# A change to a kernel

A Trainium2 kernel in raw Bass. Each change is traced through the code before it is run; then its result is given, and at the end why.

## The inputs

From the reference program:

~~~python
kernel_name = 'mk_gnn_preln_d1_gnn_r64_054b67'
_drawn_inputs = setup_inputs
def setup_inputs(seed: int=0):
    np.random.seed(seed)
    _w = jnp.asarray
    def _rec_inputs():
        import jax
        import jax.numpy as jnp
        _gk = jax.random.key(seed)
        x = -0.0005207 + 1.001 * jax.random.normal(jax.random.fold_in(_gk, 1), (100000, 128), jnp.float32)
        src = jax.random.randint(jax.random.fold_in(_gk, 2), (25000,), 0, 100000, jnp.int32)
        dst = jnp.minimum((100000 * jax.random.uniform(jax.random.fold_in(_gk, 3), (25000,)) ** 2.0).astype(jnp.int32), 99999)
        _o = jnp.argsort(dst, stable=True)
        src = src[_o]
        dst = dst[_o]
        edge_type_50 = jax.random.randint(jax.random.fold_in(_gk, 12), (25000,), 0, 50, jnp.int32)
        return (x, src, dst, edge_type_50)
    x, src, dst, edge_type_50 = _rec_inputs()
    def _L0_gnn_setup():
        import jax, jax.numpy as jnp
        import numpy as np
        N_ENT = 256
        N_REL = 50
        D = 128
        B = 4
        E = 4096
        key = jax.random.key(seed)
        k1, k2, k3, k4, k5, k6 = jax.random.split(key, 6)
        x = jax.random.normal(k1, (N_ENT, D), dtype=jnp.float32)
        bases = jax.random.normal(k2, (B, D, D), dtype=jnp.float32) * 0.05
        comps = jax.random.normal(k3, (N_REL, B), dtype=jnp.float32)
        alpha = jax.random.normal(k4, (N_REL, 1), dtype=jnp.float32)
        edge_index = jax.random.randint(k5, (2, E), 0, N_ENT, dtype=jnp.int64)
        edge_type = jax.random.randint(k6, (E,), 0, N_REL, dtype=jnp.int64)
        return {'x': x, 'bases': bases, 'comps': comps, 'alpha': alpha, 'edge_index': edge_index, 'edge_type': edge_type}
    _L0_gnn_all = _L0_gnn_setup()
    _L0_gnn_in = {k: v for k, v in _L0_gnn_all.items() if k in ('bases', 'comps', 'alpha')}
    del _L0_gnn_all
    return {'x': x, 'src': src, 'dst': dst, 'edge_type_50': edge_type_50, 'L0_gnn_bases': _L0_gnn_in['bases'], 'L0_gnn_comps': _L0_gnn_in['comps'], 'L0_gnn_alpha': _L0_gnn_in['alpha']}
def setup_inputs(seed=0):
    import zlib
    import numpy as np
    out = dict(_drawn_inputs(seed))
    spreads = {}
    factors = {}
    for name, (base, spread) in spreads.items():
        noise = np.random.default_rng([zlib.crc32(name.encode()), seed]).standard_normal(out[name].shape)
        drawn = base * np.exp(spread * noise) if base else spread * noise
        out[name] = jnp.asarray(drawn.astype(out[name].dtype))
    for name, factor in factors.items():
        out[name] = (out[name] * factor).astype(out[name].dtype)
    return out
~~~

## The kernel

This version passes the check below. Parts that the changes do not touch are left out, as marked.

~~~python
from contextlib import ExitStack
import concourse.bass as bass
from concourse import mybir
ALU = mybir.AluOpType
# ... lines 5 to 10 stand in the diff
EPS = 1e-5
def padded_rows(nodes):
    return -(-(nodes + GROUP * P + 1) // P) * P
def build(nc, x, src, dst, edge_type, bases, comps, alpha, out):
    N, D = x.shape
    E = src.shape[0]
    R, B = comps.shape
    TILES = -(-E // P)
    GROUPS = TILES // GROUP
    HALF = TILES // 2
    assert D == P and TILES == GROUPS * GROUP and TILES == 2 * HALF and HALF <= P and GROUPS % 2 == 1
    LAST_ROWS = E // P - HALF
    LAST_EDGES = E % P
    LAST_GROUP = E - (GROUPS - 1) * GROUP * P
    SPARE = N
    PAD_NODE = N + GROUP * P
    CHUNKS = 7
    CH = -(-(PAD_NODE // P + 1) // CHUNKS)
# ... lines 29 to 54 stand in the diff
        iota_h = sb("iota_h", [P, HI], F16)
# ... lines 56 to 94 stand in the diff
        sums = gathered
        pst = ctx.enter_context(nc.psum_tensor("pst", [P, 8, BANK], F32))
        copied = sem("copied")
        tables_loaded = sem("tables_loaded")
        padded = sem("padded")
        weights_loaded = sem("weights_loaded")
        iota_ready = sem("iota_ready")
        ident_ready = sem("ident_ready")
        ident_cleared = sem("ident_cleared")
        dve_step = sem("dve_step")
        table_float = sem("table_float")
        table_turned = sem("table_turned")
        idx_ready = sem("idx_ready")
        hot_ready = sem("hot_ready")
        hot_used = sem("hot_used")
# ... lines 110 to 126 stand in the diff
        norm_ready = sem("norm_ready")
        h_ready = sem("h_ready")
# ... lines 129 to 134 left out
        message_ready = sem("message_ready")
# ... lines 136 to 138 left out
        scatter_idx_ready = sem("scatter_idx_ready")
        sums_ps = sem("sums_ps")
# ... lines 141 to 155 stand in the diff
            def load_table(slot, array):
                sp.dma_start(table_i[:, slot, :], array[0:HALF * P].rearrange("(t p) -> t p", p=P)) \
                    .then_inc(tables_loaded, 16)
                full = (HALF + LAST_ROWS) * P
                sp.dma_start(table_i[0:LAST_ROWS, slot + 1, :],
# ... lines 161 to 181 stand in the diff
                    sp.wait_ge(same_ready, GROUP * (i - 1))
                n = LAST_GROUP if last else GROUP * P
                sp.dma_start(src_row[:, b, 0:n],
                             src[bass.ds(i * (GROUP * P), n)].rearrange("(o e) -> o e", o=1).to_broadcast([P, n])) \
# ... lines 186 to 197 stand in the diff
            pool.wait_ge(ident_cleared, 2)
            pool.affine_select(out=ident[:], in_=ident[:], compare_op=ALU.not_equal, fill=1.0, base=0,
                               pattern=[[-1, P]], channel_multiplier=1).then_inc(ident_ready, 1)
            pool.affine_select(out=later[:, 0:P], in_=later[:, 0:P], compare_op=ALU.is_ge, fill=0.0, base=0,
                               pattern=[[1, P]], channel_multiplier=-1).then_inc(ident_ready, 1)
            pool.wait_ge(idx_ready, 1)
            def gather_rows(i, b):
                if not (isinstance(i, int) and i < 2):
                    pool.wait_ge(rows_kept, i - 1)
                pool.tensor_copy(gather_idx[:, b, :], dst_i[:, bass.ds(i * GROUP, GROUP)]).then_inc(idx_staged, 1)
                pool.wait_ge(idx_staged, i + 1)
                pool.sem_inc(pool_turn)
                for j in range(GROUP):
                    pool.indirect_dma_start(gathered[:, b, j, :], None, x,
# ... lines 212 to 236 stand in the diff
                if not (isinstance(i, int) and i == 0):
                    pool.wait_ge(scattered, 16 * GROUP * i)
                pool.sem_inc(pool_turn)
                for j in range(GROUP):
# ... lines 241 to 247 stand in the diff
            def step(ins):
                steps[0] += 1
                ins.then_inc(dve_step, 1)
# ... lines 251 to 271 stand in the diff
                                   spare[:].rearrange("p (g j) -> p g j", g=1).to_broadcast([P, GROUPS, GROUP]),
                                   ALU.subtract))
            dve.nop().then_inc(idx_ready, 1)
            def hots(i, b):
                if not (isinstance(i, int) and i < 2):
                    dve.wait_ge(hot_used, GROUP * (i - 1))
                for j in range(GROUP):
# ... lines 279 to 281 left out
                    dve.tensor_scalar(hi_hot[:, b, j, :], iota_h[:], hi_f[:, bass.ds(t, 1)], None,
                                      ALU.is_equal).then_inc(hot_ready, 1)
            groups(hots, dve)
            dve.wait_ge(hot_used, TILES)
            dve.tensor_copy(degree[:, 0:BANK], pst[:, 0, :]).then_inc(degree_copied, 1)
            dve.tensor_copy(degree[:, BANK:HI], pst[:, 1, 0:HI - BANK]).then_inc(degree_copied, 1)
            for c in range(CHUNKS):
# ... lines 289 to 313 stand in the diff
                    t = i * GROUP + j
                    last = dve.bn_stats(stats[:, bass.ds(t, 1), :].rearrange("p a s -> p (a s)"),
                                        rows[:, bass.ds(t, 1), :].rearrange("p a d -> p (a d)"))
                last.then_inc(stats_ready, 1)
            groups(row_stats, dve)
            dve.wait_ge(stats_ready, GROUPS)
# ... lines 320 to 322 left out
            step(dve.tensor_tensor(var[:], spread0, spread1, ALU.add))
            step(dve.scalar_tensor_tensor(out=var[:], in0=gap[:], scalar=D / 4, in1=var[:], op0=ALU.mult,
                                          op1=ALU.add))
            step(dve.tensor_tensor(shift[:], mean0, mean1, ALU.add))
            dve.nop().then_inc(root_in, 1)
            dve.wait_ge(root_done, 1)
            step(dve.reciprocal(rstd[:], rstd[:]))
# ... lines 330 to 347 stand in the diff
                for j in range(GROUP):
                    t = i * GROUP + j
                    u = pst[:, 4 + j, :].rearrange("p (b f) -> p b f", b=B)
                    c = coef[:, bass.ds(t, 1), :].rearrange("p a b -> p (a b)")
                    dve.wait_ge(first_part, t + 1)
                    dve.scalar_tensor_tensor(out=part_sum[:, b, j, :], in0=u[:, 1, :], scalar=c[:, 1:2],
                                             in1=part_sum[:, b, j, :], op0=ALU.mult, op1=ALU.add) \
                        .then_inc(second_part, 1)
                for j in range(GROUP):
                    t = i * GROUP + j
                    u = pst[:, 4 + j, :].rearrange("p (b f) -> p b f", b=B)
                    c = coef[:, bass.ds(t, 1), :].rearrange("p a b -> p (a b)")
                    dve.wait_ge(second_part, t + 1)
                    dve.scalar_tensor_tensor(out=part_sum[:, b, j, :], in0=u[:, 2, :], scalar=c[:, 2:3],
                                             in1=part_sum[:, b, j, :], op0=ALU.mult, op1=ALU.add) \
                        .then_inc(third_part, 1)
                for j in range(GROUP):
                    t = i * GROUP + j
                    u = pst[:, 4 + j, :].rearrange("p (b f) -> p b f", b=B)
                    c = coef[:, bass.ds(t, 1), :].rearrange("p a b -> p (a b)")
                    dve.wait_ge(third_part, t + 1)
                    dve.scalar_tensor_tensor(out=rows[:, bass.ds(t, 1), :].rearrange("p a d -> p (a d)"),
# ... lines 370 to 383 stand in the diff
                    dve.wait_ge(sums_ps, i - 1)
                    dve.wait_ge(scattered, 16 * GROUP * (i - 1))
                for j in range(GROUP):
                    t = i * GROUP + j
                    w = (GROUP - j) * P
                    dve.scalar_tensor_tensor(out=same[:, b, j, 0:w], in0=src_row[:, b, j * P:],
                                             scalar=src_f[:, bass.ds(t, 1)], in1=later[:, 0:w],
                                             op0=ALU.is_equal, op1=ALU.mult,
                                             accum_out=copies[:, b, j:j + 1]).then_inc(same_ready, 1)
                dve.wait_ge(same_ready, GROUP * (i + 1))
                dve.scalar_tensor_tensor(out=keep[:, b, :], in0=copies[:, b, :], scalar=1.0,
                                         in1=src_less_spare[:, bass.ds(i * GROUP, GROUP)], op0=ALU.is_equal,
                                         op1=ALU.mult).then_inc(keep_ready, 1)
# ... lines 397 to 437 stand in the diff
                for j in range(GROUP):
                    t = i * GROUP + j
                    last = act.activation(h[:, b, j, :], rows[:, bass.ds(t, 1), :].rearrange("p a d -> p (a d)"),
                                          ACT.Relu, bias=shift[:, bass.ds(t, 1)], scale=rstd[:, bass.ds(t, 1)])
                last.then_inc(h_ready, 1)
# ... lines 443 to 448 left out
            def first(i, b, j):
                t = i * GROUP + j
                act.wait_ge(product_ready, t + 1)
                if not (isinstance(i, int) and i < 2):
                    act.wait_ge(message_ready, GROUP * (i - 1))
                act.activation(part_sum[:, b, j, :], pst[:, 4 + j, 0:D], ACT.Copy,
                               scale=coef[:, bass.ds(t, 1), :].rearrange("p a b -> p (a b)")[:, 0:1]) \
                    .then_inc(first_part, 1)
            act.wait_ge(norm_ready, 2)
# ... lines 458 to 460 left out
            def transform(i, b):
                first(i, b, 0)
                first(i, b, 1)
                if not (isinstance(i, int) and i + 1 >= GROUPS):
                    keep_turned(i + 1, 1 - b)
                if not (isinstance(i, int) and i + 2 >= GROUPS):
# ... lines 467 to 483 stand in the diff
            pe.wait_ge(table_float, 1)
            for k in range(4):
                last = pe.transpose(pst[:, 2, k * HALF:(k + 1) * HALF], table_f[:, k, :], ident[0:HALF, 0:HALF])
            last.then_inc(table_turned, 1)
            def histogram(i, b):
                for j in range(GROUP):
                    t = i * GROUP + j
                    start = isinstance(i, int) and i == 0 and j == 0
                    stop = isinstance(i, int) and i == GROUPS - 1 and j == GROUP - 1
                    pe.wait_ge(hot_ready, t + 1)
                    pe.matmul(pst[:, 0, :], lo_hot[:, b, j, :], hi_hot[:, b, j, 0:BANK], start=start, stop=stop)
                    pe.matmul(pst[:, 1, 0:HI - BANK], lo_hot[:, b, j, :], hi_hot[:, b, j, BANK:HI],
                              start=start, stop=stop).then_inc(hot_used, 1)
            groups(histogram, pe)
            pe.wait_ge(degree_copied, 2)
# ... lines 499 to 513 stand in the diff
                    pe.wait_ge(h_turned_ready, i - 1)
                for j in range(GROUP):
                    last = pe.transpose(pst[:, 2 + b, j * P:(j + 1) * P], h[:, b, j, :], ident[:])
                last.then_inc(h_turned_ps, 1)
            def multiply(i, b):
                if not (isinstance(i, int) and i + 1 >= GROUPS):
                    turn(i + 1, 1 - b)
                pe.wait_ge(h_turned_ready, i + 1)
                for j in range(GROUP):
                    if not (isinstance(i, int) and i < 1):
# ... lines 524 to 534 stand in the diff
                    for s in range(t + 1):
                        last = pe.matmul(pst[:, b, t * P:(t + 1) * P], same[:, b, s, (t - s) * P:(t - s + 1) * P],
# ... lines 537 to 543 stand in the diff
    import concourse.bacc as _bacc
    from concourse import mybir as _mybir
# ... lines 546 to 553 left out
    args.append(nc.dram_tensor("out_dram", (padded_rows(nodes), width), _mybir.dt.float32,
                               kind="ExternalOutput").ap())
# ... lines 556 to 558 left out
~~~

## The check

Each version is built for the chip and then run in the instruction-level simulator with its race detector on. The run must end, and the outputs must be finite and agree with the reference within bounds. A version can fail by a data race, a semaphore race, a deadlock, NaN or inf, wrong values, a read of memory that it has not written, or a refusal by the build. The simulator fills memory that was never written with NaN and refuses most reads of bytes that still belong to an earlier tile.

## Change 1, to the kernel above

~~~diff
--- before.py
+++ after.py
@@ -5,6 +5,7 @@
 ACT = mybir.ActivationFunctionType
 F32 = mybir.dt.float32
 F16 = mybir.dt.float16
+BF16 = mybir.dt.bfloat16
 I32 = mybir.dt.int32
 P = 128
 GROUP = 4
@@ -29,26 +30,35 @@
     CH += CH % 2
     HI = CHUNKS * CH
     BANK = 512
-    TYPE_TILES = 7
-    TYPE_STEPS = TILES // TYPE_TILES
-    TYPE_EDGES = TYPE_TILES * P
-    assert TYPE_STEPS * TYPE_TILES == TILES
-    COPIES = 25
+    PARTS = 2
+    LOW = 2048
+    SPLITS = 3
+    COPIES = GROUPS + 1
     COPY_ROWS = N // COPIES
-    assert COPY_ROWS * COPIES == N
-    degree_dram = nc.dram_tensor("degree_table", (HI * P, 1), F32, kind="Internal").ap()
+    EARLY_COPIES = COPIES - (GROUPS - 1) // 2
+    IN_FLIGHT = 3
+    ROOT_AT, STORE_AT = 34, 40
+    INVERT_AT = 16
+    LEAD = 26
+    W = GROUP * P
+    assert COPY_ROWS * COPIES == N and E < PARTS * LOW * LOW
+    inverse_root_dram = nc.dram_tensor("inverse_root_table", (HI * P, 1), F32, kind="Internal").ap()
+    edge_row_dram = nc.dram_tensor("edge_rows", (2, TILES * P), F16, kind="Internal").ap()
     with ExitStack() as ctx:
         def sb(name, shape, dt=F32):
             return ctx.enter_context(nc.sbuf_tensor(name, shape, dt))
         def sem(name):
             return ctx.enter_context(nc.semaphore(name))
-        table_i = sb("table_i", [HALF, 4, P], I32)
+        table_i = sb("table_i", [HALF, 6, P], I32)
         table_f = sb("table_f", [HALF, 4, P])
+        table_hi = sb("table_hi", [HALF, 2, P], I32)
+        table_row = sb("table_row", [HALF, 4, P], F16)
         src_f = sb("src_f", [P, TILES])
         src_i = sb("src_i", [P, TILES], I32)
         dst_i = sb("dst_i", [P, TILES], I32)
-        part_i = sb("part_i", [P, 2, TILES], I32)
+        part_i = sb("part_i", [P, 3, TILES], I32)
         lo_f = sb("lo_f", [P, TILES])
+        dst_lo_f = sb("dst_lo_f", [P, TILES])
         hi_f = sb("hi_f", [P, TILES])
         src_less_spare = sb("src_less_spare", [P, TILES])
         iota_i = sb("iota_i", [P, HI], I32)
@@ -56,39 +66,51 @@
         ident = sb("ident", [P, P])
         later = sb("later", [P, GROUP * P])
         eps = sb("eps", [P, 1])
-        type_id_i = sb("type_id_i", [P, 1], I32)
-        type_id = sb("type_id", [P, 1])
+        chunk_id_i = sb("chunk_id_i", [P, CHUNKS], I32)
+        chunk_id = sb("chunk_id", [P, CHUNKS])
         spare_i = sb("spare_i", [P, GROUP], I32)
         spare = sb("spare", [P, GROUP])
         comps_sb = sb("comps_sb", [R, B])
         alpha_sb = sb("alpha_sb", [R, 1])
         scaled_comps = sb("scaled_comps", [R, B])
-        type_row = sb("type_row", [R, 2, TYPE_EDGES], I32)
-        type_hot = sb("type_hot", [R, 2, TYPE_EDGES])
+        comps_rest = sb("comps_rest", [R, B])
+        comps_split = sb("comps_split", [R, SPLITS, B], BF16)
         coef = sb("coef", [P, TILES, B])
-        lo_hot = sb("lo_hot", [P, 2, GROUP, P], F16)
-        hi_hot = sb("hi_hot", [P, 2, GROUP, HI], F16)
+        work = sb("work", [P, 7168])
+        def part(start, size, dt=F32):
+            return work[:, start:start + size].bitcast(dt) if dt != F32 else work[:, start:start + size]
+        hot_size = GROUP * P
+        lo_hot = part(0, hot_size, F16).rearrange("p (b j n) -> p b j n", b=2, j=GROUP)
+        hi_hot = part(hot_size, GROUP * HI, F16).rearrange("p (b j n) -> p b j n", b=2, j=GROUP)
         degree = sb("degree", [P, HI])
         degree_turned = sb("degree_turned", [CH, CHUNKS, P])
+        edge_row = sb("edge_row", [P, 2, 2, W], F16)
+        node_hot = part(0, CHUNKS * W, F16).rearrange("p (b c e) -> p b c e", b=2, c=CHUNKS)
+        type_hot = part(CHUNKS * W, W, BF16).rearrange("p (b e) -> p b e", b=2)
+        degree_i = sb("degree_i", [CH, CHUNKS, P], I32)
+        degree_parts = sb("degree_parts", [CH, PARTS, CHUNKS, P], F16)
+        inverse_root = sb("inverse_root", [CH, CHUNKS, P])
+        masked = sb("masked", [P, GROUP, P])
+        picked = sb("picked", [P, 2, GROUP])
         gather_idx = sb("gather_idx", [P, 2, GROUP], I32)
         gathered = sb("gathered", [P, 2, GROUP, D])
         rows = sb("rows", [P, TILES, D])
         look_idx = sb("look_idx", [P, 2, GROUP], I32)
         looked = sb("looked", [P, 2, GROUP])
-        edge_degree = sb("edge_degree", [P, 2, TILES])
-        inv_root = sb("inv_root", [P, 2, TILES])
-        root = sb("root", [P, 2, TILES])
+        dst_degree = sb("dst_degree", [P, TILES])
+        dst_root = sb("dst_root", [P, TILES])
+        src_norm = sb("src_norm", [P, TILES])
         stats = sb("stats", [P, TILES, 6])
         gap = sb("gap", [P, TILES])
         var = sb("var", [P, TILES])
         rstd = sb("rstd", [P, TILES])
         shift = sb("shift", [P, TILES])
         bases_sb = sb("bases_sb", [D, B, D])
-        h = sb("h", [P, 2, GROUP, D])
-        h_turned = sb("h_turned", [D, 2, GROUP, P])
-        part_sum = sb("part_sum", [P, 2, GROUP, D])
+        h = part(0, 2 * W).rearrange("p (b j d) -> p b j d", b=2, j=GROUP)
+        h_turned = part(2 * W, 2 * W).rearrange("p (b j e) -> p b j e", b=2, j=GROUP)
+        part_sum = part(4 * W, 2 * W).rearrange("p (b j d) -> p b j d", b=2, j=GROUP)
         src_row = sb("src_row", [P, 2, GROUP * P], I32)
-        same = sb("same", [P, 2, GROUP, GROUP * P])
+        same = part(6 * W, 8 * W).rearrange("p (b j e) -> p b j e", b=2, j=GROUP)
         copies = sb("copies", [P, 2, GROUP])
         keep = sb("keep", [P, 2, GROUP])
         scatter_idx = sb("scatter_idx", [P, 2, GROUP], I32)
@@ -110,17 +132,25 @@
         degree_copied = sem("degree_copied")
         degree_turned_ps = sem("degree_turned_ps")
         degree_ready = sem("degree_ready")
-        degree_stored = sem("degree_stored")
-        type_loaded = [sem(f"type_loaded{b}") for b in range(2)]
-        type_hot_ready = sem("type_hot_ready")
-        coef_ps = sem("coef_ps")
-        coef_copied = sem("coef_copied")
+        table_clamped = sem("table_clamped")
+        table_root = sem("table_root")
+        table_ready = sem("table_ready")
+        inverse_ready = sem("inverse_ready")
+        table_stored = sem("table_stored")
+        row_table_ready = sem("row_table_ready")
+        rows_stored = sem("rows_stored")
+        edge_row_loaded = [sem(f"edge_row_loaded{b}") for b in range(2)]
+        turned_hot_ready = sem("turned_hot_ready")
+        look_ps = sem("look_ps")
+        picked_ready = sem("picked_ready")
+        degree_kept = sem("degree_kept")
+        coef_kept = sem("coef_kept")
         idx_staged = sem("idx_staged")
         row_gathered = [sem(f"row_gathered{b}") for b in range(2)]
         rows_kept = sem("rows_kept")
         look_staged = sem("look_staged")
         look_done = [sem(f"look_done{b}") for b in range(2)]
-        look_kept = sem("look_kept")
+        src_norm_ready = sem("src_norm_ready")
         stats_ready = sem("stats_ready")
         root_in = sem("root_in")
         root_done = sem("root_done")
@@ -141,15 +171,20 @@
         sums_ready = sem("sums_ready")
         scattered = sem("scattered")
         pool_turn = sem("pool_turn")
-        def groups(body, eng):
-            body(0, 0)
-            body(1, 1)
-            with eng.Fori(0, GROUPS - 6, 2) as k:
-                body(k + 2, 0)
-                body(k + 3, 1)
-            body(GROUPS - 3, 0)
-            body(GROUPS - 2, 1)
-            body(GROUPS - 1, 0)
+        def groups(body, eng, first=0, end=GROUPS):
+            i = first
+            while i < 2:
+                body(i, i % 2)
+                i += 1
+            loop_end = min(end, GROUPS - 3)
+            if loop_end > i:
+                assert i % 2 == 0 and (loop_end - i) % 2 == 0
+                with eng.Fori(i, loop_end - 1, 2) as k:
+                    body(k, 0)
+                    body(k + 1, 1)
+                i = loop_end
+            for j in range(i, end):
+                body(j, j % 2)
         block = ctx.enter_context(nc.Block())
         @block.sync
         def _(sp):
@@ -161,21 +196,45 @@
                              array[HALF * P:full].rearrange("(t p) -> t p", p=P)).then_inc(tables_loaded, 16)
                 sp.dma_start(table_i[LAST_ROWS:LAST_ROWS + 1, slot + 1, 0:LAST_EDGES],
                              array[full:E].rearrange("(t p) -> t p", t=1)).then_inc(tables_loaded, 16)
-            sp.wait_ge(padded, 3)
+            sp.wait_ge(padded, 4)
             load_table(0, dst)
             load_table(2, src)
+            load_table(4, edge_type)
             sp.dma_start(comps_sb[:], comps).then_inc(weights_loaded, 16)
             sp.dma_start(alpha_sb[:], alpha).then_inc(weights_loaded, 16)
             sp.dma_start(bases_sb[:], bases.rearrange("b d f -> d b f")).then_inc(weights_loaded, 16)
-            for i in range(COPIES):
-                a = i * COPY_ROWS
-                sp.dma_start(out[a:a + COPY_ROWS, :].rearrange("(a b) d -> a (b d)", a=16),
-                             x[a:a + COPY_ROWS, :].rearrange("(a b) d -> a (b d)", a=16)).then_inc(copied, 16)
             extra = out.shape[0] - N
             sp.dma_start(out[N:N + extra, :], x[0:extra, :]).then_inc(copied, 16)
-            sp.wait_ge(degree_ready, CHUNKS)
-            sp.dma_start(degree_dram.rearrange("(c r l) o -> r c (l o)", c=CHUNKS, l=P), degree_turned[:]) \
-                .then_inc(degree_stored, 16)
+            sp.wait_ge(row_table_ready, 2)
+            for k in range(2):
+                sp.dma_start(edge_row_dram[k, :].rearrange("(h t p) -> t h p", h=2, p=P),
+                             table_row[:, 2 * k:2 * k + 2, :]).then_inc(rows_stored, 16)
+            def copy(i):
+                if not (isinstance(i, int) and i < IN_FLIGHT):
+                    sp.wait_ge(copied, 16 * (i - IN_FLIGHT + 1))
+                a = i * COPY_ROWS
+                sp.dma_start(out[bass.ds(a, COPY_ROWS), :].rearrange("(a b) d -> a (b d)", a=16),
+                             x[bass.ds(a, COPY_ROWS), :].rearrange("(a b) d -> a (b d)", a=16)) \
+                    .then_inc(copied, 16)
+            for i in range(IN_FLIGHT):
+                copy(i)
+            with sp.Fori(IN_FLIGHT, EARLY_COPIES) as k:
+                copy(k)
+            sp.wait_ge(rows_stored, 32)
+            def load_edge_row(i, b):
+                if not (isinstance(i, int) and i < 2):
+                    sp.wait_ge(turned_hot_ready, i - 1)
+                sp.dma_start(edge_row[:, b, :, :],
+                             edge_row_dram[:, bass.ds(i * W, W)].rearrange("(o k) e -> o k e", o=1)
+                             .to_broadcast([P, 2, W])).then_inc(edge_row_loaded[b], 16)
+            load_edge_row(0, 0)
+            load_edge_row(1, 1)
+            with sp.Fori(1, (GROUPS - 1) // 2) as k:
+                load_edge_row(2 * k, 0)
+                load_edge_row(2 * k + 1, 1)
+                copy(EARLY_COPIES - 1 + k)
+            load_edge_row(GROUPS - 1, 0)
+            copy(COPIES - 1)
             def load_src_row(i, b):
                 last = isinstance(i, int) and i == GROUPS - 1
                 if not (isinstance(i, int) and i < 2):
@@ -186,12 +245,13 @@
                     .then_inc(src_row_loaded[b], 16)
             groups(load_src_row, sp)
             sp.wait_ge(copied, 16 * (COPIES + 1))
-            sp.wait_ge(degree_stored, 16)
+            sp.wait_ge(rows_stored, 32)
+            sp.wait_ge(table_stored, 16)
             sp.wait_ge(scattered, 16 * TILES)
         @block.gpsimd
         def _(pool):
             pool.iota(iota_i[:], [[1, HI]], base=0, channel_multiplier=0).then_inc(iota_ready, 1)
-            pool.iota(type_id_i[:], [[0, 1]], base=0, channel_multiplier=1).then_inc(iota_ready, 1)
+            pool.iota(chunk_id_i[:], [[CH, CHUNKS]], base=0, channel_multiplier=1).then_inc(iota_ready, 1)
             pool.iota(spare_i[:], [[P, GROUP]], base=SPARE, channel_multiplier=1).then_inc(iota_ready, 1)
             pool.memset(ident[:], 0.0).then_inc(ident_cleared, 1)
             pool.memset(later[:], 1.0).then_inc(ident_cleared, 1)
@@ -212,25 +272,23 @@
                                             bass.IndirectOffsetOnAxis(ap=gather_idx[:, b, j:j + 1], axis=0)) \
                         .then_inc(row_gathered[b], 16)
             groups(gather_rows, pool)
-            pool.wait_ge(degree_stored, 16)
-            for side, index in enumerate((dst_i, src_i)):
-                if side:
-                    pool.wait_ge(idx_ready, 2)
-                def look_up(i, b, side=side, index=index):
-                    done = side * GROUPS
-                    if not (isinstance(i, int) and done + i < 2):
-                        pool.wait_ge(look_kept, done + i - 1)
-                    q = (b + side) % 2
-                    pool.tensor_copy(look_idx[:, q, :], index[:, bass.ds(i * GROUP, GROUP)]) \
-                        .then_inc(look_staged, 1)
-                    pool.wait_ge(look_staged, done + i + 1)
-                    pool.sem_inc(pool_turn)
-                    for j in range(GROUP):
-                        pool.indirect_dma_start(looked[:, q, j:j + 1], None, degree_dram,
-                                                bass.IndirectOffsetOnAxis(ap=look_idx[:, q, j:j + 1], axis=0)) \
-                            .then_inc(look_done[q], 16)
-                groups(look_up, pool)
-            pool.wait_ge(copied, 16 * (COPIES + 1))
+            pool.wait_ge(table_stored, 16)
+            pool.wait_ge(idx_ready, 2)
+            def keep_looked(i, b):
+                pool.wait_ge(look_done[b], (i - b) * (8 * GROUP) + 16 * GROUP)
+                pool.tensor_copy(src_norm[:, bass.ds(i * GROUP, GROUP)], looked[:, b, :]).then_inc(src_norm_ready, 1)
+            def look_up(i, b):
+                if not (isinstance(i, int) and i < 2):
+                    keep_looked(i - 2, b)
+                pool.tensor_copy(look_idx[:, b, :], src_i[:, bass.ds(i * GROUP, GROUP)]).then_inc(look_staged, 1)
+                if not (isinstance(i, int) and i < 2):
+                    pool.wait_ge(src_norm_ready, i - 1)
+                pool.wait_ge(look_staged, i + 1)
+                pool.sem_inc(pool_turn)
+                for j in range(GROUP):
+                    pool.indirect_dma_start(looked[:, b, j:j + 1], None, inverse_root_dram,
+                                            bass.IndirectOffsetOnAxis(ap=look_idx[:, b, j:j + 1], axis=0)) \
+                        .then_inc(look_done[b], 16)
             def scatter(i, b):
                 pool.wait_ge(scatter_idx_ready, i + 1)
                 pool.wait_ge(sums_ready, GROUP * (i + 1))
@@ -241,7 +299,18 @@
                     pool.indirect_dma_start(out, bass.IndirectOffsetOnAxis(ap=scatter_idx[:, b, j:j + 1], axis=0),
                                             sums[:, b, j, :], None, bounds_check=out.shape[0] - 1,
                                             oob_is_err=True, compute_op=ALU.add).then_inc(scattered, 16)
-            groups(scatter, pool)
+            groups(look_up, pool, 0, LEAD)
+            pool.wait_ge(copied, 16 * (COPIES + 1))
+            def scatter_and_look_up(i, b):
+                scatter(i, b)
+                look_up(i + LEAD, b)
+            groups(scatter_and_look_up, pool, 0, GROUPS - 1 - LEAD)
+            scatter(GROUPS - 1 - LEAD, (GROUPS - 1 - LEAD) % 2)
+            look_up(GROUPS - 1, 0)
+            keep_looked(GROUPS - 2, 1)
+            keep_looked(GROUPS - 1, 0)
+            scatter(GROUPS - LEAD, (GROUPS - LEAD) % 2)
+            groups(scatter, pool, GROUPS - LEAD + 1, GROUPS)
         @block.vector
         def _(dve):
             steps = [0]
@@ -251,21 +320,29 @@
                 dve.wait_ge(dve_step, steps[0])
             dve.memset(table_i[:, 1, :], 0).then_inc(padded, 1)
             dve.memset(table_i[:, 3, :], PAD_NODE).then_inc(padded, 1)
+            dve.memset(table_i[:, 5, :], 0).then_inc(padded, 1)
             dve.memset(eps[:], EPS).then_inc(padded, 1)
             dve.wait_ge(iota_ready, 3)
             dve.tensor_copy(iota_h[:], iota_i[:])
-            dve.tensor_copy(type_id[:], type_id_i[:])
+            dve.tensor_copy(chunk_id[:], chunk_id_i[:])
             step(dve.tensor_copy(spare[:], spare_i[:]))
-            dve.wait_ge(tables_loaded, 16 * 6)
-            dve.tensor_copy(table_f[:], table_i[:]).then_inc(table_float, 1)
+            dve.wait_ge(tables_loaded, 16 * 9)
+            dve.tensor_copy(table_f[:], table_i[:, 0:4, :]).then_inc(table_float, 1)
+            step(dve.tensor_scalar(table_hi[:], table_i[:, 0:2, :], P.bit_length() - 1, None,
+                                   ALU.logical_shift_right))
+            dve.tensor_copy(table_row[:, 0:2, :], table_hi[:]).then_inc(row_table_ready, 1)
+            dve.tensor_copy(table_row[:, 2:4, :], table_i[:, 4:6, :]).then_inc(row_table_ready, 1)
             dve.wait_ge(table_turned, 1)
             turned = pst[:, 2, 0:4 * HALF].rearrange("p (k t) -> p k t", k=4)
             dve.tensor_copy(dst_i[:].rearrange("p (k t) -> p k t", k=2), turned[:, 0:2, :]).then_inc(idx_ready, 1)
+            dve.wait_ge(idx_ready, 1)
             step(dve.tensor_copy(src_i[:].rearrange("p (k t) -> p k t", k=2), turned[:, 2:4, :]))
             step(dve.tensor_copy(src_f[:].rearrange("p (k t) -> p k t", k=2), turned[:, 2:4, :]))
             step(dve.tensor_scalar(part_i[:, 0, :], src_i[:], P.bit_length() - 1, None, ALU.logical_shift_right))
             step(dve.tensor_scalar(part_i[:, 1, :], src_i[:], P - 1, None, ALU.bitwise_and))
+            step(dve.tensor_scalar(part_i[:, 2, :], dst_i[:], P - 1, None, ALU.bitwise_and))
             dve.tensor_copy(hi_f[:], part_i[:, 0, :])
+            dve.tensor_copy(dst_lo_f[:], part_i[:, 2, :])
             step(dve.tensor_copy(lo_f[:], part_i[:, 1, :]))
             step(dve.tensor_tensor(src_less_spare[:].rearrange("p (g j) -> p g j", j=GROUP),
                                    src_f[:].rearrange("p (g j) -> p g j", j=GROUP),
@@ -289,25 +366,51 @@
                 dve.wait_ge(degree_turned_ps, min(c - c % 4 + 4, CHUNKS))
                 dve.tensor_copy(degree_turned[:, c, :], pst[0:CH, 3 + c // 4, (c % 4) * P:(c % 4 + 1) * P]) \
                     .then_inc(degree_ready, 1)
+            dve.wait_ge(degree_ready, CHUNKS)
+            dve.tensor_scalar(inverse_root[:], degree_turned[:], 1.0, None, ALU.max).then_inc(table_clamped, 1)
+            step(dve.tensor_copy(degree_i[:], degree_turned[:]))
+            step(dve.tensor_scalar(degree_i[:], degree_i[:], LOW - 1, None, ALU.bitwise_and))
+            step(dve.tensor_copy(degree_parts[:, 0, :, :], degree_i[:]))
+            step(dve.tensor_tensor(degree_parts[:, 1, :, :], degree_turned[:], degree_parts[:, 0, :, :],
+                                   ALU.subtract))
             dve.wait_ge(weights_loaded, 16 * 3)
-            step(dve.tensor_scalar(scaled_comps[:], comps_sb[:], alpha_sb[:, 0:1], None, ALU.mult))
-            for s in range(TYPE_STEPS):
-                b = s % 2
-                dve.wait_ge(type_loaded[b], 16 * (s // 2 + 1))
-                if s >= 2:
-                    dve.wait_ge(coef_ps, s - 1)
-                dve.tensor_scalar(type_hot[:, b, :], type_row[:, b, :], type_id[0:R, 0:1], None, ALU.is_equal) \
-                    .then_inc(type_hot_ready, 1)
-                if s >= 1:
-                    copy_coef = s - 1
-                    dve.wait_ge(coef_ps, copy_coef + 1)
-                    dve.tensor_copy(coef[:, copy_coef * TYPE_TILES:s * TYPE_TILES, :],
-                                    pst[:, 5 + copy_coef % 2, 0:TYPE_TILES * B]
-                                    .rearrange("p (t b) -> p t b", b=B)).then_inc(coef_copied, 1)
-            dve.wait_ge(coef_ps, TYPE_STEPS)
-            step(dve.tensor_copy(coef[:, (TYPE_STEPS - 1) * TYPE_TILES:, :],
-                                 pst[:, 5 + (TYPE_STEPS - 1) % 2, 0:TYPE_TILES * B]
-                                 .rearrange("p (t b) -> p t b", b=B)))
+            step(dve.tensor_scalar(comps_rest[:], comps_sb[:], alpha_sb[:, 0:1], None, ALU.mult))
+            for k in range(SPLITS):
+                step(dve.tensor_copy(comps_split[:, k, :], comps_rest[:]))
+                if k < SPLITS - 1:
+                    step(dve.tensor_tensor(comps_rest[:], comps_rest[:], comps_split[:, k, :], ALU.subtract))
+            dve.nop().then_inc(table_ready, 1)
+            def turned_hots(i, b):
+                dve.wait_ge(edge_row_loaded[b], (i - b) * 8 + 16)
+                if not (isinstance(i, int) and i < 2):
+                    dve.wait_ge(look_ps, i - 1)
+                for c in range(CHUNKS):
+                    dve.tensor_scalar(node_hot[0:CH, b, c, :], edge_row[0:CH, b, 0, :], chunk_id[0:CH, c:c + 1], None,
+                                      ALU.is_equal)
+                dve.tensor_scalar(type_hot[0:R, b, :], edge_row[0:R, b, 1, :], chunk_id[0:R, 0:1], None,
+                                  ALU.is_equal).then_inc(turned_hot_ready, 1)
+            def pick(i, b):
+                dve.wait_ge(look_ps, i + 1)
+                for j in range(GROUP):
+                    dve.scalar_tensor_tensor(out=masked[:, j, :], in0=iota_h[:, 0:P],
+                                             scalar=dst_lo_f[:, bass.ds(i * GROUP + j, 1)],
+                                             in1=pst[:, 2 + b, j * P:(j + 1) * P], op0=ALU.is_equal, op1=ALU.mult,
+                                             accum_out=picked[:, b, j:j + 1]).then_inc(picked_ready, 1)
+                dve.tensor_copy(coef[:, bass.ds(i * GROUP, GROUP), :].rearrange("p t b -> p (t b)"),
+                                pst[:, 4 + b, 0:GROUP * B]).then_inc(coef_kept, 1)
+                dve.wait_ge(picked_ready, GROUP * (i + 1))
+                dve.tensor_copy(dst_degree[:, bass.ds(i * GROUP, GROUP)], picked[:, b, :]).then_inc(degree_kept, 1)
+            def look(i, b):
+                turned_hots(i, b)
+                if not (isinstance(i, int) and i < 1):
+                    pick(i - 1, 1 - b)
+            groups(look, dve, 0, INVERT_AT)
+            dve.wait_ge(table_root, 1)
+            step(dve.reciprocal(inverse_root[:], inverse_root[:]))
+            dve.scalar_tensor_tensor(out=inverse_root[:], in0=degree_turned[:], scalar=1.0, in1=inverse_root[:],
+                                     op0=ALU.min, op1=ALU.mult).then_inc(inverse_ready, 1)
+            groups(look, dve, INVERT_AT, GROUPS)
+            pick(GROUPS - 1, 0)
             def row_stats(i, b):
                 dve.wait_ge(rows_kept, i + 1)
                 for j in range(GROUP):
@@ -330,18 +433,15 @@
             step(dve.scalar_tensor_tensor(out=shift[:], in0=shift[:], scalar=-0.5, in1=rstd[:], op0=ALU.mult,
                                           op1=ALU.mult))
             dve.nop().then_inc(norm_ready, 1)
-            def inverse_root(side):
-                d = edge_degree[:, side, :]
-                dve.wait_ge(look_kept, (side + 1) * GROUPS)
-                step(dve.tensor_scalar(inv_root[:, side, :], d, 1.0, None, ALU.max))
-                dve.nop().then_inc(root_in, 1)
-                dve.wait_ge(root_done, 2 + side)
-                step(dve.reciprocal(root[:, side, :], root[:, side, :]))
-                step(dve.scalar_tensor_tensor(out=inv_root[:, side, :], in0=d, scalar=1.0, in1=root[:, side, :],
-                                              op0=ALU.min, op1=ALU.mult))
-            inverse_root(0)
-            step(dve.tensor_tensor(coef[:], coef[:],
-                                   inv_root[:, 0, :].rearrange("p (t o) -> p t o", o=1)
+            dve.wait_ge(degree_kept, GROUPS)
+            step(dve.tensor_scalar(dst_root[:], dst_degree[:], 1.0, None, ALU.max))
+            dve.nop().then_inc(root_in, 1)
+            dve.wait_ge(root_done, 2)
+            step(dve.reciprocal(dst_root[:], dst_root[:]))
+            step(dve.scalar_tensor_tensor(out=dst_root[:], in0=dst_degree[:], scalar=1.0, in1=dst_root[:],
+                                          op0=ALU.min, op1=ALU.mult))
+            dve.wait_ge(coef_kept, GROUPS)
+            step(dve.tensor_tensor(coef[:], coef[:], dst_root[:].rearrange("p (t o) -> p t o", o=1)
                                    .to_broadcast([P, TILES, B]), ALU.mult))
             dve.nop().then_inc(norm_ready, 1)
             def messages(i, b):
@@ -370,14 +470,11 @@
                                              in0=u[:, 3, :], scalar=c[:, 3:4],
                                              in1=part_sum[:, b, j, :], op0=ALU.mult, op1=ALU.add) \
                         .then_inc(message_ready, 1)
-            groups(messages, dve)
-            inverse_root(1)
-            dve.nop().then_inc(norm_ready, 1)
             def same_src(i, b):
                 if isinstance(i, int) and i == GROUPS - 1:
                     dve.wait_ge(same_ready, GROUP * (GROUPS - 2))
                     dve.memset(src_row[:, b, LAST_GROUP:], PAD_NODE).then_inc(padded, 1)
-                    dve.wait_ge(padded, 4)
+                    dve.wait_ge(padded, 5)
                 dve.wait_ge(src_row_loaded[b], 16 * ((i - b) // 2 + 1) if isinstance(i, int) else
                             (i - b) * 8 + 16)
                 if not (isinstance(i, int) and i < 2):
@@ -397,41 +494,29 @@
                 dve.wait_ge(keep_ready, i + 1)
                 dve.tensor_tensor(scatter_idx[:, b, :], keep[:, b, :], spare[:], ALU.add) \
                     .then_inc(scatter_idx_ready, 1)
-            groups(same_src, dve)
+            def messages_and_same(i, b):
+                messages(i, b)
+                same_src(i, b)
+            groups(messages_and_same, dve)
         @block.scalar
         def _(act):
-            def load_types(s):
-                if s >= 2:
-                    act.wait_ge(type_hot_ready, s - 1)
-                n = min(TYPE_EDGES, E - s * TYPE_EDGES)
-                act.dma_start(type_row[:, s % 2, 0:n],
-                              edge_type[s * TYPE_EDGES:s * TYPE_EDGES + n].rearrange("(o e) -> o e", o=1)
-                              .to_broadcast([R, n])).then_inc(type_loaded[s % 2], 16)
-            load_types(0)
-            load_types(1)
             def keep_rows(i, b):
                 act.wait_ge(row_gathered[b], (i - b) * (8 * GROUP) + 16 * GROUP)
                 act.activation(rows[:, bass.ds(i * GROUP, GROUP), :].rearrange("p t d -> p (t d)"),
                                gathered[:, b, :, :].rearrange("p t d -> p (t d)"), ACT.Copy) \
                     .then_inc(rows_kept, 1)
-            groups(keep_rows, act)
-            for s in range(2, TYPE_STEPS):
-                load_types(s)
+            groups(keep_rows, act, 0, ROOT_AT)
+            act.wait_ge(table_clamped, 1)
+            act.activation(inverse_root[:], inverse_root[:], ACT.Sqrt).then_inc(table_root, 1)
+            groups(keep_rows, act, ROOT_AT, STORE_AT)
+            act.wait_ge(inverse_ready, 1)
+            act.dma_start(inverse_root_dram.rearrange("(c r l) o -> r c (l o)", c=CHUNKS, l=P), inverse_root[:]) \
+                .then_inc(table_stored, 16)
+            groups(keep_rows, act, STORE_AT, GROUPS)
             act.wait_ge(root_in, 1)
             act.activation(rstd[:], var[:], ACT.Sqrt, bias=eps[:, 0:1], scale=1.0 / D).then_inc(root_done, 1)
-            def keep_degrees(side):
-                def keep_looked(i, b):
-                    q = (b + side) % 2
-                    before = (i - b) * (8 * GROUP) + 16 * GROUP
-                    if side:
-                        before = before + 16 * GROUP * ((GROUPS + 1) // 2 if q == 0 else GROUPS // 2)
-                    act.wait_ge(look_done[q], before)
-                    act.activation(edge_degree[:, side, bass.ds(i * GROUP, GROUP)], looked[:, q, :], ACT.Copy) \
-                        .then_inc(look_kept, 1)
-                groups(keep_looked, act)
-                act.wait_ge(root_in, 2 + side)
-                act.activation(root[:, side, :], inv_root[:, side, :], ACT.Sqrt).then_inc(root_done, 1)
-            keep_degrees(0)
+            act.wait_ge(root_in, 2)
+            act.activation(dst_root[:], dst_root[:], ACT.Sqrt).then_inc(root_done, 1)
             def relu(i, b):
                 if not (isinstance(i, int) and i < 2):
                     act.wait_ge(h_turned_ps, i - 1)
@@ -467,17 +552,20 @@
                     relu(i + 2, b)
                 first(i, b, 2)
                 first(i, b, 3)
-            groups(transform, act)
-            keep_degrees(1)
-            act.wait_ge(norm_ready, 3)
             def scale_sums(i, b):
                 act.wait_ge(sums_ps, i + 1)
+                act.wait_ge(src_norm_ready, i + 1)
                 if not (isinstance(i, int) and i < 2):
                     act.wait_ge(scattered, 16 * GROUP * (i - 1))
                 for j in range(GROUP):
                     act.activation(sums[:, b, j, :], pst[:, b, j * P:(j + 1) * P], ACT.Copy,
-                                   scale=inv_root[:, 1, bass.ds(i * GROUP + j, 1)]).then_inc(sums_ready, 1)
-            groups(scale_sums, act)
+                                   scale=src_norm[:, bass.ds(i * GROUP + j, 1)]).then_inc(sums_ready, 1)
+            def transform_and_scale(i, b):
+                transform(i, b)
+                if not (isinstance(i, int) and i < 1):
+                    scale_sums(i - 1, 1 - b)
+            groups(transform_and_scale, act)
+            scale_sums(GROUPS - 1, 0)
         @block.tensor
         def _(pe):
             pe.wait_ge(ident_ready, 2)
@@ -499,15 +587,23 @@
             for c in range(CHUNKS):
                 pe.transpose(pst[0:CH, 3 + c // 4, (c % 4) * P:(c % 4 + 1) * P], degree[:, c * CH:(c + 1) * CH],
                              ident[:]).then_inc(degree_turned_ps, 1)
-            for s in range(TYPE_STEPS):
-                b = s % 2
-                pe.wait_ge(type_hot_ready, s + 1)
-                if s >= 2:
-                    pe.wait_ge(coef_copied, s - 1)
-                for k in range(TYPE_TILES):
-                    last = pe.matmul(pst[:, 5 + b, k * B:(k + 1) * B],
-                                     type_hot[:, b, k * P:(k + 1) * P], scaled_comps[:], start=True, stop=True)
-                last.then_inc(coef_ps, 1)
+            pe.wait_ge(table_ready, 1)
+            def look(i, b):
+                pe.wait_ge(turned_hot_ready, i + 1)
+                if not (isinstance(i, int) and i < 2):
+                    pe.wait_ge(picked_ready, GROUP * (i - 1))
+                    pe.wait_ge(coef_kept, i - 1)
+                for j in range(GROUP):
+                    for c in range(CHUNKS):
+                        for k in range(PARTS):
+                            pe.matmul(pst[:, 2 + b, j * P:(j + 1) * P], node_hot[0:CH, b, c, j * P:(j + 1) * P],
+                                      degree_parts[:, k, c, :], start=(c == 0 and k == 0),
+                                      stop=(c == CHUNKS - 1 and k == PARTS - 1))
+                    for k in range(SPLITS):
+                        last = pe.matmul(pst[:, 4 + b, j * B:(j + 1) * B], type_hot[0:R, b, j * P:(j + 1) * P],
+                                         comps_split[:, k, :], start=(k == 0), stop=(k == SPLITS - 1))
+                last.then_inc(look_ps, 1)
+            groups(look, pe)
             def turn(i, b):
                 pe.wait_ge(h_ready, i + 1)
                 if not (isinstance(i, int) and i < 2):
@@ -524,11 +620,9 @@
                         pe.wait_ge(message_ready, (i - 1) * GROUP + j + 1)
                     pe.matmul(pst[:, 4 + j, :], h_turned[:, b, j, :], bases_sb[:].rearrange("d b f -> d (b f)"),
                               start=True, stop=True).then_inc(product_ready, 1)
-            turn(0, 0)
-            groups(multiply, pe)
-            pe.wait_ge(message_ready, TILES)
             def add_same(i, b):
                 pe.wait_ge(same_ready, GROUP * (i + 1))
+                pe.wait_ge(message_ready, GROUP * (i + 1))
                 if not (isinstance(i, int) and i < 2):
                     pe.wait_ge(sums_ready, GROUP * (i - 1))
                 for t in range(GROUP):
@@ -537,7 +631,13 @@
                                          rows[:, bass.ds(i * GROUP + s, 1), :].rearrange("p a d -> p (a d)"),
                                          start=(s == 0), stop=(s == t))
                 last.then_inc(sums_ps, 1)
-            groups(add_same, pe)
+            def multiply_and_add(i, b):
+                multiply(i, b)
+                if not (isinstance(i, int) and i < 1):
+                    add_same(i - 1, 1 - b)
+            turn(0, 0)
+            groups(multiply_and_add, pe)
+            add_same(GROUPS - 1, 0)
 _INS = ['x', 'src', 'dst', 'edge_type_50', 'L0_gnn_bases', 'L0_gnn_comps', 'L0_gnn_alpha']
 def kernel(**inputs):
     import numpy as _np
~~~

### Trace

1. The diff, in order.
   - Constants: E=25000 gives TILES=196, GROUPS=49, HALF=98, CH=114, HI=798, COPIES=50, COPY_ROWS=2000, EARLY_COPIES=26, LEAD=26.
   - Buffers: `table_i` gets six slots. `table_hi`, `table_row`, `edge_row`, `degree_i`, `degree_parts`, `inverse_root`, `masked` and `picked` are new. `work` holds the hots, `h`, `h_turned`, `part_sum` and `same`.
   - `groups` gets `first` and `end`.
   - SP: edge rows go through DRAM, copies are throttled by `copied`, and `load_edge_row` is added.
   - Pool: only the src side is looked up, from `inverse_root_dram`, interleaved with scatters.
   - DVE: turned hots, `pick`, table inversion, fused messages and `same_src`.
   - ACT: square root and store inside `keep_rows`; `scale_sums` is fused.
   - PE: `look` into banks 2 to 5; `multiply` and `add_same` are fused.

2. `groups` ranges. The default runs 0, 1, then Fori(2,45,2) for 2..45, then 46, 47, 48. `look` splits at 16: 2..15, then 16..45 and the tail. `keep_rows` splits at 34 and 40: 2..33, 34..39, 40..45, tail. Pool runs look-ups 0..25, then a fused 0..21 (look-ups 26..47), then scatter 22, look-up 48, scatter 23 and 24..48. Each index occurs once and parity matches `b` everywhere.

3. Extents in `work` (4-byte words). `lo_hot` 0..512, `hi_hot` 512..3704, `node_hot` 0..3584, `type_hot` 3584..4096, `h` 0..1024, `h_turned` to 2048, `part_sum` to 3072, `same` 3072..7168. The last end equals 7168, and each size agrees with its shape (2·4·798 F16 is 3192 words).

4. Does `node_hot` overwrite hots still being read? DVE passes `dve.wait_ge(hot_used, TILES)` first, so the histogram is done. Does `same` or `h` overwrite `node_hot` or `type_hot` under PE? `pick(48)` waits `look_ps` 49, and `norm_ready` follows it on DVE. `same_src` is later on DVE. The relu reads `rstd` and `shift`; its first wait is `act.wait_ge(norm_ready, 2)`, and nothing printed removes it. The aliasing holds on the printed lines.

5. Table loads. `padded` reaches 4 (slots 1, 3, 5 and eps) before SP's `wait_ge(padded, 4)`; the later memset makes 5, matching `wait_ge(padded, 5)`. Nine loads give 144 = 16*9. `table_hi` is stepped before `table_row` reads it. SP waits `row_table_ready` 2, stores both halves as (h t p) with 2·98·128 = 25088, and waits `rows_stored` 32 before any reload. Padded tails are defined: dst 0, type 0.

6. Edge-row ring. Load i waits `turned_hot_ready` i-1, so hots i-2 have finished reading. DVE waits 16, 16, then 32 at i=2 and 400 at i=48 on `edge_row_loaded[0]` (25 loads). Counts agree.

7. One-hot lookup. `chunk_id[p,c]` = p+114c is compared with dst>>7, at most 781, exact in F16. K is 114 partitions on both operands, N=128. Degree parts are the low 11 bits and a multiple of 2048 up to 24576, both exact in F16. `pick` compares `iota_h` with `dst_lo_f` and sums one nonzero. It has one PSUM input, which the Trainium skill's PSUM page permits. Three BF16 parts carry the scaled comps nearly to fp32. Values agree with the old lookup.

8. Banks in `look`. PE at i waits `picked_ready` 4(i-1) and `coef_kept` i-1, so pick i-2 has left banks 2+b and 4+b; DVE reads the opposite pair. Could a `start` clear another open sum? Groups j follow one another to completion in bank 2+b, and types are in bank 4+b, so cleared bits belong to finished sums. Earlier reads of banks 2, 3 and 4 by DVE precede `table_ready`, whose `nop` comes after waited steps.

9. Inverse table. DVE writes the max, ACT waits `table_clamped`, DVE waits `table_root`, and the reciprocal is stepped. ACT waits `inverse_ready` and stores; Pool waits `table_stored`. The address is (c·114+r)·128+l, the node number; PAD_NODE 100512 is below 102144. Degree 0 gives 0 by the min. No cycle: DVE's first 16 looks need SP and PE only, and ACT's first 34 row groups need Pool gathers only.

10. Pool look-ups. At i=2, `keep_looked(0,0)` waits 64 on `look_done[0]`, all four gathers, before `look_idx` changes. `src_norm_ready` ≥ i-1 then clears `looked`, and `look_staged` ≥ i+1 covers the index copy. At scatter i=21 rows up to 44 are kept; before scatter 23 all 49 are. ACT's `src_norm_ready` i+1 is always reachable.

11. Does the fused pipeline deadlock? DVE `same_src(i)` waits scattered 64(i-1), which needs `scale_sums(i-2)`, run after ACT `transform(i-1)`. That needs PE `multiply(i-1)` and turn(i), which need DVE messages i-2 and relu(i), all earlier. PE `add_same(i-2)` needs `same_src(i-2)`, also earlier. DVE messages(i) need `multiply(i)`, after `add_same(i-2)`. ACT `scale_sums(i-1)` needs `add_same(i-1)`, whose `same_src(i-1)` precedes messages(i). Every edge points backward. The tails `add_same(48)` and `scale_sums(48)` match.

12. PSUM in the fused part: sums in banks 0 and 1, turns in 2 and 3, products in 4..7. `add_same(i)` waits `sums_ready` 4(i-1), so ACT has left bank b. The added `message_ready` wait orders `rows`. `sums` aliases `gathered`, which ACT has already drained in `keep_rows`.

13. The throttle: `sp.wait_ge(copied, 16 * (i - IN_FLIGHT + 1))`. At i=3 it waits 16 while the extra DMA and copies 0..2 may be in flight. The Trainium skill's DMA page warns that completions of DMAs sharing a semaphore can fill each other's counts. Is anything guarded by the partial value? No buffer is reused; `x` is only read and copies write disjoint `out` rows. The one wait that guards data, Pool's 16*51, equals the full total of 51 DMAs. Data is safe; only a strict checker's view of several same-queue increments remains open. Copy numbering: 0..2, 3..25, 26..48, 49.

14. Space: `rows` 100352 B, `work` 28672 B and the rest about 70.5 KB sum to about 199.5 KB per partition against about 212,800 B. It fits by over 5 KiB.

15. Weighing. Values, counts, banks and the wait graph close. The riskiest new data access is `same` and `h` over the hots in `work`, closed by `look_ps` 49 before `norm_ready`. The remaining exposure is the `copied` throttle, a possible semaphore-race report although no data depends on it. The forecast is a pass.

Verdict before the run: it passes the check (chance of passing: 77 in 100).

### Result

The version failed with a semaphore race.

~~~text
SemaphoreRace: SP (I-3483) waits for semaphore $100 copied >= 16, which can be met by SP (I-65) (incremented it to 16) and also by SP (I-71) (incremented it to 64): on hardware the wait may pass after either.
~~~

## Trying a fix

Step 13 already names this throttle: SP's wait for copied >= 16 is `copy(3)`, issued with the extra DMA and copies 0 to 2 all in flight. Those four share one semaphore and raise it to 64, so 16 can mix their partial increments and proves no chosen DMA finished.

~~~diff
--- before.py
+++ after.py
@@ -117,5 +117,6 @@
         sums = gathered
         pst = ctx.enter_context(nc.psum_tensor("pst", [P, 8, BANK], F32))
-        copied = sem("copied")
+        copied = [sem(f"copied{q}") for q in range(IN_FLIGHT)]
+        extra_copied = sem("extra_copied")
         tables_loaded = sem("tables_loaded")
         padded = sem("padded")
@@ -205,5 +206,5 @@
             sp.dma_start(bases_sb[:], bases.rearrange("b d f -> d b f")).then_inc(weights_loaded, 16)
             extra = out.shape[0] - N
-            sp.dma_start(out[N:N + extra, :], x[0:extra, :]).then_inc(copied, 16)
+            sp.dma_start(out[N:N + extra, :], x[0:extra, :]).then_inc(extra_copied, 16)
             sp.wait_ge(row_table_ready, 2)
             for k in range(2):
@@ -211,14 +212,12 @@
                              table_row[:, 2 * k:2 * k + 2, :]).then_inc(rows_stored, 16)
             def copy(i):
-                if not (isinstance(i, int) and i < IN_FLIGHT):
-                    sp.wait_ge(copied, 16 * (i - IN_FLIGHT + 1))
+                if i >= IN_FLIGHT:
+                    sp.wait_ge(copied[i % IN_FLIGHT], 16 * (i // IN_FLIGHT))
                 a = i * COPY_ROWS
                 sp.dma_start(out[bass.ds(a, COPY_ROWS), :].rearrange("(a b) d -> a (b d)", a=16),
                              x[bass.ds(a, COPY_ROWS), :].rearrange("(a b) d -> a (b d)", a=16)) \
-                    .then_inc(copied, 16)
-            for i in range(IN_FLIGHT):
+                    .then_inc(copied[i % IN_FLIGHT], 16)
+            for i in range(EARLY_COPIES):
                 copy(i)
-            with sp.Fori(IN_FLIGHT, EARLY_COPIES) as k:
-                copy(k)
             sp.wait_ge(rows_stored, 32)
             def load_edge_row(i, b):
@@ -230,5 +229,5 @@
             load_edge_row(0, 0)
             load_edge_row(1, 1)
-            with sp.Fori(1, (GROUPS - 1) // 2) as k:
+            for k in range(1, (GROUPS - 1) // 2):
                 load_edge_row(2 * k, 0)
                 load_edge_row(2 * k + 1, 1)
@@ -245,5 +244,7 @@
                     .then_inc(src_row_loaded[b], 16)
             groups(load_src_row, sp)
-            sp.wait_ge(copied, 16 * (COPIES + 1))
+            sp.wait_ge(extra_copied, 16)
+            for q in range(IN_FLIGHT):
+                sp.wait_ge(copied[q], 16 * len(range(q, COPIES, IN_FLIGHT)))
             sp.wait_ge(rows_stored, 32)
             sp.wait_ge(table_stored, 16)
@@ -301,5 +302,7 @@
                                             oob_is_err=True, compute_op=ALU.add).then_inc(scattered, 16)
             groups(look_up, pool, 0, LEAD)
-            pool.wait_ge(copied, 16 * (COPIES + 1))
+            pool.wait_ge(extra_copied, 16)
+            for q in range(IN_FLIGHT):
+                pool.wait_ge(copied[q], 16 * len(range(q, COPIES, IN_FLIGHT)))
             def scatter_and_look_up(i, b):
                 scatter(i, b)
~~~

Each slot now has one copy in flight, and copy i waits for every earlier increment of its slot, so no uncounted increment can meet a wait. The slots carry 17, 17 and 16 copies, which SP and Pool await together with the extra DMA. The indices become Python integers, so two loops over copies are unrolled. Three more semaphores and a longer SP stream are small risks; the larger one is a second fault that the first report hid. Chance of passing: 77 in 100.

The patched version passed the check.

The run confirms that one semaphore per slot cures the race; it was not run on a chip. The throttle is slightly tighter than before: when copy i is issued, copy i-3 has finished, so at most three copies are in flight. The old wait for 16 * (i - 2), against 16 * (i + 1) issued, could leave four, and it named no particular copy. The patch gives up two `Fori` loops, unrolled into a longer SP stream. Splitting off the spare-row DMA was not tested alone.

## Why change 1 failed

Where DMAs of 16 each share a semaphore, as here, an increment that a wait did not count is safe only when it is ordered after the wait or after the increments that the wait counted. The semaphore check enforces this, and the Trainium skill's DMA page gives the hardware reason: DMAs in flight finish per engine, so a partial shared count does not say which one landed. Before the change, the only waits on `copied` were for the full total.

On a chip no data hangs on the throttle: it reuses no buffer, copies write disjoint rows, and Pool's wait was the full 16·51 = 816. By the code only the checker objects (not run on a chip).

The trace in hindsight. Step 13 quoted the faulty line and its four DMAs in flight, then asked a different question: "Is anything guarded by the partial value?" Safe data does not answer the check, which fails a version for a semaphore race. Setting the value waited for against the total already issued would have settled it before the run. Calling that "a strict checker's view" left the failure open, and step 15 then ranked it as mere exposure below a pass.

The contrast was in the printed code. `edge_row_loaded[b]` waits (i - b) * 8 + 16, the full total issued on that semaphore by then. The patched version gives `copied` the same property, slot by slot. Recounted, step 3's extents, step 6's 400 for 25 loads, step 10's kept groups, step 13's copy numbering and step 14's roughly 199.5 KB hold.

To carry over. When a change adds a rolling throttle on a DMA semaphore, compare each waited value with the total that can have been issued on it before the wait passes. A wait below that total is a semaphore race for this check, even if no data depends on it, unless every increment it does not count is ordered after the increments it does count.
